# A change to a kernel

A Trainium2 kernel in Tile. Each change is traced through the code before it is run; then its result is given, and at the end why.

## The reference

~~~python
import numpy as np
import jax
import jax.numpy as jnp
def _softmax(x, axis=-1):
    return jax.nn.softmax(x, axis=axis)
def _gelu(x):
    return jax.nn.gelu(x, approximate=True)
def _silu(x):
    return jax.nn.silu(x)
def _sigmoid(x):
    return jax.nn.sigmoid(x)
def _layernorm(x, axis=-1, eps=1e-5):
    m = jnp.mean(x, axis=axis, keepdims=True)
    v = jnp.var(x, axis=axis, keepdims=True)
    return (x - m) / jnp.sqrt(v + eps)
def _scatter_add(tgt, idx, src, axis=0):
    return tgt.at[idx].add(src)
def _segment_sum(src, seg, n):
    return jax.ops.segment_sum(src, seg, n)
kernel_name = 'mk_adj_preln_d2_adj_512_b33270'
def setup_inputs(seed: int = 0):
    np.random.seed(seed)
    _w = jnp.asarray
    def _rec_inputs():
        import jax
        import jax.numpy as jnp
        _gk = jax.random.key(seed)
        x = -0.0005207 + 1.001 * jax.random.normal(jax.random.fold_in(_gk, 1), (4096, 512), jnp.float32)
        _a = jax.random.bernoulli(jax.random.fold_in(_gk, 2), 0.00195312, (4096, 4096))
        _a = jnp.logical_or(_a, jnp.swapaxes(_a, -1, -2))
        _a = jnp.logical_or(_a, jnp.eye(4096, dtype=bool))
        _af = _a.astype(jnp.float32)
        _af = _af * jax.random.uniform(jax.random.fold_in(_gk, 3), (4096, 4096), jnp.float32, 0.05, 1e+09)
        adj = _af
        return x, adj
    x, adj = _rec_inputs()
    def _L0_gnn_setup():
        import jax, jax.numpy as jnp
        import numpy as np
        N, IN_DIM, H, D = (4096, 512, 8, 64)
        NEG = -1000000000.0
        key = jax.random.key(seed)
        k1, k2, k3, k4, k5, k6 = jax.random.split(key, 6)
        data = jax.random.normal(k1, (N, IN_DIM), dtype=jnp.float32)
        r = jax.random.uniform(k2, (N, N), dtype=jnp.float32)
        connectivity = jnp.where(r < 0.05, 0.0, NEG).astype(jnp.float32)
        lim_w = float(np.sqrt(6.0 / (IN_DIM + H * D)))
        W = jax.random.uniform(k3, (H * D, IN_DIM), jnp.float32, -lim_w, lim_w)
        b = jnp.zeros((H * D,), jnp.float32)
        lim_p = float(np.sqrt(6.0 / (H * D + 1)))
        src_proj = jax.random.uniform(k4, (1, H, D), jnp.float32, -lim_p, lim_p)
        trg_proj = jax.random.uniform(k5, (1, H, D), jnp.float32, -lim_p, lim_p)
        return {'data': data, 'connectivity': connectivity, 'W': W, 'b': b, 'src_proj': src_proj, 'trg_proj': trg_proj}
    _L0_gnn_all = _L0_gnn_setup()
    _L0_gnn_in = {k: v for k, v in _L0_gnn_all.items() if k in ('W', 'b', 'src_proj', 'trg_proj', )}
    del _L0_gnn_all
    def _L1_gnn_setup():
        import jax, jax.numpy as jnp
        import numpy as np
        N = 4096
        INPUT_DIM = 512
        KEY_DIM = 64
        OUT_DIM = 512
        N_HEADS = 8
        def _xavier_normal(key, shape, gain):
            fan_in, fan_out = (shape[-2], shape[-1])
            std = gain * (2.0 / (fan_in + fan_out)) ** 0.5
            return jax.random.normal(key, shape, dtype=jnp.float32) * std
        key = jax.random.key(seed)
        kx, ka, kk, kq, kv, ko = jax.random.split(key, 6)
        gain = 2.0 ** 0.5
        node_matrix = jax.random.normal(kx, (N, INPUT_DIM), dtype=jnp.float32)
        adjacency_matrix = jax.random.randint(ka, (N, N), 0, 2).astype(jnp.float32)
        Wks = _xavier_normal(kk, (N_HEADS, INPUT_DIM, KEY_DIM), gain)
        Wqs = _xavier_normal(kq, (N_HEADS, INPUT_DIM, KEY_DIM), gain)
        Wvs = _xavier_normal(kv, (N_HEADS, INPUT_DIM, KEY_DIM), gain)
        Wo = _xavier_normal(ko, (N_HEADS, KEY_DIM, OUT_DIM), gain)
        return {'node_matrix': node_matrix, 'adjacency_matrix': adjacency_matrix, 'Wks': Wks, 'Wqs': Wqs, 'Wvs': Wvs, 'Wo': Wo}
    _L1_gnn_all = _L1_gnn_setup()
    _L1_gnn_in = {k: v for k, v in _L1_gnn_all.items() if k in ('Wks', 'Wqs', 'Wvs', 'Wo', )}
    del _L1_gnn_all
    return {
        "x": x,
        "adj": adj,
        "L0_gnn_W": _L0_gnn_in["W"],
        "L0_gnn_b": _L0_gnn_in["b"],
        "L0_gnn_src_proj": _L0_gnn_in["src_proj"],
        "L0_gnn_trg_proj": _L0_gnn_in["trg_proj"],
        "L1_gnn_Wks": _L1_gnn_in["Wks"],
        "L1_gnn_Wqs": _L1_gnn_in["Wqs"],
        "L1_gnn_Wvs": _L1_gnn_in["Wvs"],
        "L1_gnn_Wo": _L1_gnn_in["Wo"],
    }
def reference(x, adj, L0_gnn_W, L0_gnn_b, L0_gnn_src_proj, L0_gnn_trg_proj, L1_gnn_Wks, L1_gnn_Wqs, L1_gnn_Wvs, L1_gnn_Wo):
    import jax
    import jax.numpy as jnp
    def _L0_gnn_ref(data, connectivity, W, b, src_proj, trg_proj):
        import jax, jax.numpy as jnp
        import numpy as np
        N, IN_DIM, H, D = (4096, 512, 8, 64)
        NEG = -1000000000.0
        data1 = (data @ W.T + b).reshape(N, H, D)
        src = jnp.einsum('nhd,xhd->nh', data1, src_proj)
        trg = jnp.einsum('nhd,xhd->nh', data1, trg_proj)
        e = src.T[:, :, None] + trg.T[:, None, :]
        e = jnp.where(e >= 0, e, 0.01 * e)
        e = e + connectivity[None, :, :]
        scores = jax.nn.softmax(e, axis=-1)
        out = jnp.einsum('hnm,hmd->hnd', scores, data1.transpose(1, 0, 2))
        out = out.transpose(1, 0, 2).reshape(N, H * D)
        return out
    def _L1_gnn_ref(node_matrix, adjacency_matrix, Wks, Wqs, Wvs, Wo):
        import jax, jax.numpy as jnp
        import numpy as np
        N = 4096
        INPUT_DIM = 512
        KEY_DIM = 64
        OUT_DIM = 512
        N_HEADS = 8
        def _xavier_normal(key, shape, gain):
            fan_in, fan_out = (shape[-2], shape[-1])
            std = gain * (2.0 / (fan_in + fan_out)) ** 0.5
            return jax.random.normal(key, shape, dtype=jnp.float32) * std
        n = adjacency_matrix.shape[0]
        adj = jnp.maximum(adjacency_matrix, jnp.eye(n, dtype=adjacency_matrix.dtype))
        keys = jnp.einsum('nj,hjk->hnk', node_matrix, Wks)
        queries = jnp.einsum('nj,hjk->hnk', node_matrix, Wqs)
        values = jnp.einsum('nj,hjk->hnk', node_matrix, Wvs)
        key_dim = Wks.shape[-1]
        atts = jnp.einsum('hqk,hmk->hqm', queries, keys) / key_dim ** 0.5
        atts = atts - 1e+16 * (1.0 - adj)[None, :, :]
        atts = jax.nn.softmax(atts, axis=-1)
        return jnp.einsum('hqm,hmk,hko->qo', atts, values, Wo)
    h = jnp.maximum(_layernorm(x, axis=-1), 0.0)
    x = x + _L0_gnn_ref(h, adj, L0_gnn_W, L0_gnn_b, L0_gnn_src_proj, L0_gnn_trg_proj)
    h = jnp.maximum(_layernorm(x, axis=-1), 0.0)
    x = x + _L1_gnn_ref(h, adj, L1_gnn_Wks, L1_gnn_Wqs, L1_gnn_Wvs, L1_gnn_Wo)
    return x
_drawn_inputs = setup_inputs
def setup_inputs(seed=0):
    import zlib
    import numpy as np
    out = dict(_drawn_inputs(seed))
    spreads = {'L0_gnn_b': (0.0, 0.1)}
    factors = {}
    for name, (base, spread) in spreads.items():
        noise = np.random.default_rng([zlib.crc32(name.encode()), seed]).standard_normal(out[name].shape)
        drawn = base * np.exp(spread * noise) if base else spread * noise
        out[name] = jnp.asarray(drawn.astype(out[name].dtype))
    for name, factor in factors.items():
        out[name] = (out[name] * factor).astype(out[name].dtype)
    return out
~~~

## The kernel

This version passes the check below. Parts that the changes do not touch are left out, as marked.

~~~python
from collections import deque
from contextlib import ExitStack
import concourse.bass as bass
import concourse.tile as tile
from concourse import mybir
from concourse._compat import with_exitstack
from concourse.masks import make_identity
F32 = mybir.dt.float32
F32R = mybir.dt.float32r
BF16 = mybir.dt.bfloat16
I32 = mybir.dt.int32
AF = mybir.ActivationFunctionType
ALU = mybir.AluOpType
AX = mybir.AxisListType
PSUM = bass.MemoryType.PSUM
DRAM = bass.MemoryType.DRAM
P = 128
# ... lines 18 to 27 left out
class Background:
# ... lines 29 to 31 left out
    def add(self, gen):
        self.queue.append(gen)
# ... lines 34 to 41 left out
    def close(self):
        while self.open:
            self.step()
# ... lines 45 to 47 left out
class Later:
# ... lines 49 to 51 left out
    def add(self, lag, fn, *args):
        self.due.append((self.now + lag, fn, args))
        self.due = deque(sorted(self.due, key=lambda d: d[0]))
# ... lines 55 to 59 left out
    def flush(self):
        while self.due:
            _, fn, args = self.due.popleft()
            fn(*args)
# ... lines 64 to 78 left out
):
    nc = tc.nc
    N, DM = x.shape
    H, D = src_proj.shape[1:]
    HD = H * D
    NB = N // P
    KC = DM // P
    HC = HD // P
    W = 512
    RB = W // P
    NW = N // W
    GC = 8
    NG = NB // GC
    RPT = P // H
    assert DM == 512 and HD == 512 and D == 64 and N % 2048 == 0
    const = ctx.enter_context(tc.tile_pool(name="const", bufs=1))
    dram = ctx.enter_context(tc.tile_pool(name="dram", bufs=1, space=DRAM))
    ident = const.tile([P, P], F32, name="ident")
    make_identity(nc, ident)
    identb = const.tile([P, P], BF16, name="identb")
    nc.vector.tensor_copy(identb, ident)
    ones = const.tile([P, P], F32, name="ones")
    nc.gpsimd.memset(ones, 1.0)
    onesb = const.tile([P, P], BF16, name="onesb")
    nc.gpsimd.memset(onesb, 1.0)
    headb = const.tile([P, 32], BF16, name="headb")
# ... lines 105 to 114 stand in the diff
    nc.gpsimd.memset(nbound, -BOUND1)
    d1_d = dram.tile([P, NB, HD], F32, name="d1_d")
    v0_d = dram.tile([HC, P, NB, 2 * D], F32, name="v0_d")
    s_d = dram.tile([NB, P, H], F32, name="s_d")
    t_d = dram.tile([NB * H, P], F32, name="t_d")
    r_d = dram.tile([NB * H, P], F32, name="r_d")
    den_d = dram.tile([2, 4, W], F32, name="den_d")
    rec_d = dram.tile([2, 2, W], F32, name="rec_d")
    x1_d = dram.tile([N, DM], F32, name="x1_d")
    k_d = dram.tile([HC, NG, P, 2, GC // 2, 2 * P], F32, name="k_d")
    v1_d = dram.tile([HC, NG, P, GC, 2 * D], F32, name="v1_d")
    q_d = dram.tile([NW, HC, P, 2, W], F32, name="q_d")
    pen0_d = dram.tile([N // 512, P, 4, W], BF16, name="pen0_d")
    w1_d = dram.tile([3, 2, P, 2, KC, HD // 2], F32, name="w1_d")
    kg_d = dram.tile([P, HC, N], F32, name="kg_d")
    qg_d = dram.tile([P, HC, N], F32, name="qg_d")
    stat = ctx.enter_context(tc.tile_pool(name="stat", bufs=1))
    amax = stat.tile([P, NB], F32, name="amax")
    top = stat.tile([P, NB], F32, name="top")
    kn = stat.tile([P, NW], F32, name="kn")
    qn = stat.tile([P, NW], F32, name="qn")
    flags = stat.tile([P, 2], I32, name="flags")
    mvl = stat.tile([P, RB, 2], F32, name="mvl")
    px = ctx.enter_context(tc.tile_pool(name="mx1", bufs=1))
# ... lines 139 to 152 left out
    def normalizer(pool, xt, mv, rstd):
        nc.vector.reciprocal(rstd, rstd)
# ... lines 155 to 164 left out
    def tops(nb):
        blk = slice(nb * RB, (nb + 1) * RB)
        nc.vector.tensor_scalar(top[:, blk], amax[:, blk], 1.0, -1.0, ALU.max, ALU.add)
# ... lines 168 to 178 left out
    def penalty(diag, dst, sl, m, nb, r):
        rb = nb * RB + r
        if m == nb:
            diag = diag()
            nc.vector.tensor_max(diag, sl[:, bass.ts(r, P)], ident)
            nc.vector.tensor_scalar(diag, diag, 0.0, -1.0, ALU.max, ALU.add)
        nc.vector.tensor_scalar(sl, sl, 0.0, -1.0, ALU.max, ALU.add)
        if m == nb:
            nc.vector.tensor_copy(sl[:, bass.ts(r, P)], diag)
        nc.vector.tensor_scalar(dst, sl, BIG, top[:, rb : rb + 1], ALU.mult, ALU.subtract)
    def features(pc, pwn, pw, pb, pst, psm, prepare=None, logits=None):
# ... lines 190 to 194 left out
        if logits is not None:
            nc.scalar.activation(pw.tile([P, 1], F32, name="first"), eps, AF.Sqrt)
            tp = pst.tile([P, 512], F32, tag="tp", name="warm")
# ... lines 198 to 206 left out
        for kc in range(KC):
            tp = pst.tile([P, 512], F32, tag="tp", name="wtp")
            for c in range(HC):
                nc.tensor.transpose(tp[:, bass.ts(c, P)], wn[:, c, bass.ts(kc, P)], ident)
# ... lines 211 to 219 left out
        def turn(k):
            nb, j = divmod(k, RB)
            tp = pst.tile([P, 512], F32, tag="tp", name="htp")
            hn = hns.pop(k)
            for kc in range(KC):
                nc.tensor.transpose(tp[:, bass.ts(kc, P)], hn[:, bass.ts(kc, P)], ident)
            if j == 0 and nb + 1 < NW:
                load(nb + 1)
            if j == 2 and nb + 1 < NW:
# ... lines 229 to 238 left out
        for k in range(NB + 1):
            if k < NB:
# ... lines 241 to 251 left out
                for n, (a, w) in enumerate(((0, 0), (0, 1), (1, 0))):
# ... lines 253 to 267 left out
    at = [[] for _ in range(NW)]
    def masks(nb, ptp):
# ... lines 270 to 272 left out
        MB = N // 512
        last = None
# ... lines 275 to 284 left out
        for m in range(MB):
            nxt = load(m + 1) if m + 1 < MB else None
            for j in range(4):
                tp = ptp.tile([P, 512], F32, tag="tp", name="atp")
                for r in range(RB):
                    nc.tensor.transpose(tp[:, bass.ts(r, P)], sl[:, r, bass.ts(j, P)], ident)
                if nxt is not None:
                    exps(nxt, j)
                if last is not None:
                    (nc.vector.tensor_copy if len(at[nb]) % 6 == 5 else nc.scalar.copy)(*last)
                    at[nb].append(last[0])
                last = slots0[(nb * NB + 4 * m + j) % (NB + 1)], tp
                yield True
            sl = nxt
        nc.scalar.copy(*last)
        at[nb].append(last[0])
    def first_masks(pool, ptp):
        MB = N // 512
        parts = [pool.tile([P, MB], F32, name=f"mx{r}") for r in range(RB)]
        nmax = pool.tile([P, RB], F32, name="nmax0")
        for r in range(RB):
            for m in range(MB):
                a = slots0[4 * m + r]
                nc.sync.dma_start(a, adj[bass.ts(r, P), bass.ts(m, 512)])
                nc.vector.tensor_reduce(parts[r][:, m : m + 1], a, AX.X, ALU.max)
                yield
            nc.vector.tensor_reduce(amax[:, r : r + 1], parts[r], AX.X, ALU.max)
            nc.vector.tensor_scalar_mul(nmax[:, r : r + 1], amax[:, r : r + 1], -1.0)
        tops(0)
        for m in range(MB):
# ... lines 315 to 319 left out
            for j in range(4):
                tp = ptp.tile([P, 512], F32, tag="tp", name="atp")
                for r in range(RB):
                    nc.tensor.transpose(tp[:, bass.ts(r, P)], slots0[4 * m + r][:, bass.ts(j, P)], ident)
                tps.append(tp)
            for j, tp in enumerate(tps):
                nc.scalar.copy(slots0[4 * m + j], tp)
                at[0].append(slots0[4 * m + j])
# ... lines 328 to 332 left out
    with ExitStack() as s0:
# ... lines 334 to 339 left out
        plg = s0.enter_context(tc.tile_pool(name="p0l", bufs=1, space=PSUM))
# ... lines 341 to 345 left out
        state = {}
        def prepare(wn):
            rows = pc.tile([H, 2, HD], F32, name="rows")
            for s, proj in enumerate((src_proj, trg_proj)):
# ... lines 350 to 352 left out
            own = ident[:H, :H].unsqueeze(2).to_broadcast([H, H, D])
            for s in range(2):
                mine = rows[:, s, :].rearrange("p (h d) -> p h d", d=D)
                nc.vector.tensor_mul(mine, mine, own)
            tp = pst.tile([P, 512], F32, tag="tp", name="rtp")
            for c in range(HC):
                for s in range(2):
                    nc.tensor.transpose(
                        tp[:, (2 * c + s) * H : (2 * c + s + 1) * H], rows[:, s, bass.ts(c, P)], ident[:H, :H]
# ... lines 362 to 364 left out
            tp = pst.tile([P, 512], F32, tag="tp", name="wap")
            for kc in range(KC + 1):
                for c in range(HC):
                    lhsT = wn[:, c, bass.ts(kc, P)] if kc < KC else bcol[:, c : c + 1].to_broadcast([P, P])
# ... lines 369 to 375 left out
            nc.vector.tensor_reduce(
                fold, ident.rearrange("p (k a) -> p a k", a=2 * H), AX.X, ALU.add
            )
        def logits(k, hT):
            nb, j = divmod(k, RB)
            if j == 0:
                state["lp"] = plg.tile([P, W], F32, name="lp")
            lp = state["lp"]
            for kc in range(KC):
                r = 32 * kc
                nc.tensor.matmul(
                    lp[r : r + 32, bass.ts(j, P)], lhsT=wa[:, kc].rearrange("p t a -> p (t a)"),
                    rhs=hT[:, bass.ts(kc, P)], start=True, stop=True, tile_position=(0, r),
                )
            if j == RB - 1:
# ... lines 391 to 396 left out
                nc.vector.tensor_add(
                    logit[:, blk].rearrange("p r s h -> p r (s h)"),
                    lp[:, : RB * 2 * H].rearrange("p (r a) -> p r a", r=RB), ba.unsqueeze(1).to_broadcast([P, RB, 2 * H]),
# ... lines 400 to 403 left out
        def values0(nb, d1):
            blk = slice(nb * RB, (nb + 1) * RB)
            for r in range(RB):
                d1h = d1[:, r, :].rearrange("p (h d) -> p h d", d=D)
                nc.gpsimd.tensor_mul(
                    d1h, d1h, wexp[:, nb * RB + r, :].unsqueeze(2).to_broadcast([P, H, D])
                )
            for c in range(HC):
                nc.sync.dma_start(v0_d[c][:, blk, :], d1[:, :, bass.ts(c, 2 * D)])
        def spreads():
            ext = pc.tile([P, P], F32, name="ext")
            nc.gpsimd.memset(ext, 0.0)
            by_head = trg.rearrange("p rb h -> p h rb")
# ... lines 417 to 419 left out
            tp = pst.tile([P, 512], F32, tag="tp", name="etp")
            nc.tensor.transpose(tp[:, :P], ext, ident)
# ... lines 422 to 424 left out
            nc.vector.tensor_scalar_mul(ediag, ident, ecol)
            tp = pst.tile([P, 512], F32, tag="tp", name="ebp")
# ... lines 427 to 429 left out
            tmax = tb[:, :H].unsqueeze(1).to_broadcast([P, NB, H])
# ... lines 431 to 439 left out
            def rows_to(rows, dst):
                flat = rows.rearrange("p rb h -> p (rb h)")
                for k in range(NB // RPT):
                    tp = pst.tile([P, 512], F32, tag="tp", name="ttp")
                    nc.tensor.transpose(tp[:, :P], flat[:, bass.ts(k, P)], ident)
# ... lines 445 to 464 left out
            nc.sync.dma_start(s_d.rearrange("rb p h -> p rb h"), src)
        bg = Background()
        late = Later()
        bg.add(first_masks(pw, pst))
        bx = Background()
        bx.add(load_amax(1, pmx))
        for nb, j, d1 in features(pc, psl, pw, pb, pst, psm, prepare, logits):
            if j == RB - 1:
                late.add(1, values0, nb, d1)
# ... lines 474 to 478 left out
            late.step()
        late.flush()
# ... lines 481 to 495 left out
    def load_weights(dst, w, kc):
        nc.sync.dma_start(
            dst.rearrange("p (h d) -> p h d", d=D), (wks, wqs, wvs)[w][:, bass.ts(kc, P), :].rearrange("h p d -> p h d")
# ... lines 499 to 515 left out
    def projections(nb, x1t, pw, weights, ph, ptp, between=None, mv=None):
# ... lines 517 to 525 left out
        nc.vector.tensor_scalar(f, amax[:, blk], 1.0, 1.0 / D**0.5, ALU.is_le, ALU.mult)
# ... lines 527 to 531 left out
        for j in range(RB):
            tp = ptp.tile([P, 512], F32, tag="tp", name="h1tp")
            for kc in range(KC):
                nc.tensor.transpose(tp[:, bass.ts(kc, P)], hn[:, bass.ts(kc, P)], ident)
# ... lines 536 to 543 left out
        parts = [(n, a, w, kc) for n, (a, w) in enumerate(((0, 0), (0, 1), (1, 0))) for kc in range(KC)]
        mp = ptp.tile([P, 512], F32, tag="tp", name="mpf")
# ... lines 546 to 550 left out
        for kind in range(2):
            sq = pw.tile([P, HC, W], BF16, name="sq")
            for c in range(HC):
                mp = ptp.tile([P, 512], F32, tag="tp", name="mpk")
                for n, a, w, kc in parts:
# ... lines 556 to 570 left out
                if kind == 0:
                    g, cp = (nb * RB) // GC, ((nb * RB) % GC) // 2
                    kd = k_d[c, g, :, :, cp : cp + RB // 2, :]
                    parts_ = hl.bitcast(F32).rearrange("p t (k n) -> p t k n", n=2 * P)
                    nc.sync.dma_start(kd[:D], parts_[:D])
                    for t in range(2):
                        nc.sync.dma_start(kd[D:, 1 - t], parts_[D:, t])
# ... lines 578 to 582 left out
            np_ = ptp.tile([P, 512], F32, tag="tp", name="mpn")
            for c in range(HC):
                r = 32 * c
                nc.tensor.matmul(
                    np_[r : r + 32, :], lhsT=headb, rhs=sq[:, c, :], start=True, stop=True, tile_position=(0, r)
# ... lines 588 to 594 left out
        for half in range(2):
            for j in range(RB):
                mp = ptp.tile([P, 512], F32, tag="tp", name="mpv")[:, : HD // 2]
                for n, a, w, kc in parts:
# ... lines 599 to 612 left out
    def denominators(pool, dsb, slot):
        nc.sync.dma_start(den_d[slot], dsb[0:P:32, :])
# ... lines 615 to 617 left out
    def reciprocals(pool, dn, slot, rb):
        rc = pool.tile([P, 8], F32, name="rc")
        nc.vector.tensor_add(rc, dn[:, 0, :], dn[:, 1, :])
        nc.vector.reciprocal(rc, rc)
        nc.sync.dma_start(rec_d[slot].rearrange("i (a b) -> (i a) b", b=8), rc)
        for i in range(2):
            nc.sync.dma_start(rb[i * D : (i + 1) * D, :], rec_d[slot][i].partition_broadcast(D))
        return rb
    def layer0():
        with ExitStack() as s:
# ... lines 628 to 631 left out
            pu = s.enter_context(tc.tile_pool(name="f0u", bufs=8))
# ... lines 633 to 638 left out
            po = s.enter_context(tc.tile_pool(name="f0o", bufs=2, space=PSUM))
            pd = s.enter_context(tc.tile_pool(name="f0d", bufs=1, space=PSUM))
            fin = Background()
            pj = Background()
            late = Later()
            def store(nb, c, x1t):
                cols = bass.ts(c, 2 * D)
                nc.sync.dma_start(rows_of(x1_d, nb)[:, :, cols], x1t[:, :, cols])
            def finish_by_rows(osb, dsb, x1t):
                dt = ptp.tile([P, 512], F32, tag="tp", name="dtp")
                for r in range(RB):
                    nc.tensor.transpose(dt[:, bass.ts(r, P)], dsb[:, bass.ts(r, P)], ident)
                tp = ptp.tile([P, 512], F32, tag="tp", name="otp")
                for r in range(RB):
                    nc.tensor.transpose(tp[:, bass.ts(r, P)], osb[:, bass.ts(r, P)], ident)
                rc = pe.tile([P, RB, 2], F32, name="rcr")
                parts = dt.rearrange("p (r k i e) -> p r k i e", r=RB, k=2, i=2)
                nc.vector.tensor_copy(rc, parts[:, :, 0, :, 0])
                nc.vector.tensor_add(rc, rc, parts[:, :, 1, :, 0])
                nc.vector.reciprocal(rc, rc)
                cols = x1t[:, :, bass.ts(HC - 1, 2 * D)]
                o4 = osb.rearrange("p (r i d) -> p r i d", r=RB, i=2)
                nc.vector.tensor_mul(
                    o4, tp.rearrange("p (r i d) -> p r i d", r=RB, i=2), rc.unsqueeze(3).to_broadcast([P, RB, 2, D])
                )
                nc.vector.tensor_add(cols, cols, osb.rearrange("p (r i) -> p r i", r=RB))
                store(NW - 1, HC - 1, x1t)
# ... lines 666 to 670 left out
            def finish(nb, c, osb, dsb, x1t):
                if nb == NW - 1 and c == HC - 1:
                    finish_by_rows(osb, dsb, x1t)
                    return
                dn = denominators(pe, dsb, c % 2)
                yield
                yield
                rec = reciprocals(pe, dn, c % 2, dsb)
                yield
                yield
                nc.vector.tensor_mul(osb, osb, rec)
                yield
                tp = ptp.tile([P, 512], F32, tag="tp", name="otp")
                for r in range(RB):
                    nc.tensor.transpose(tp[:, bass.ts(r, P)], osb[:, bass.ts(r, P)], ident)
                yield True
                cols = x1t[:, :, bass.ts(c, 2 * D)]
                nc.vector.tensor_add(cols, cols, tp.rearrange("p (r i) -> p r i", r=RB))
                if nb == NW - 1:
                    store(nb, c, x1t)
                elif c == HC - 1:
                    nc.sync.dma_start(rows_of(x1_d, nb), x1t)
                    if nb + 1 < NW:
                        pj.add(projections(nb, x1t, pw, lambda k: weights(pwt, k), ph, ptp))
                yield
            def row_factors(nb, c):
                rbt = []
                for i in range(2):
                    t = pr.tile([P, W], F32, name="rbt")
                    nc.sync.dma_start(
                        t.rearrange("p (rb n) -> p rb n", n=P),
                        r_d.rearrange("(rb h) n -> h rb n", h=H)[2 * c + i, nb * RB : (nb + 1) * RB, :]
                        .partition_broadcast(P),
                    )
                    rbt.append(t)
# ... lines 706 to 717 left out
            def values(o, vt, m, ps):
                for i in range(2):
                    nc.tensor.matmul(
                        o[i * D : (i + 1) * D, :], lhsT=vt[:, m % 4, i * D : (i + 1) * D], rhs=ps[i],
                        start=(m == 0), stop=(m == NB - 1),
                    )
            def singles(d, c, m, ps0, ps, last):
                for k in range(2):
                    for i in range(2):
                        r = 64 * k + 32 * i
                        tc.keep_in_program_order(nc.tensor.matmul(
                            d[r : r + 32, :], lhsT=wexp[:, m - 1 + k, 2 * c + i : 2 * c + i + 1].to_broadcast([P, 32]),
                            rhs=(ps0, ps)[k][i], start=False, stop=last, tile_position=(0, r),
                        ))
            def presums(c, m, us, ps0, ps):
                for i in range(2):
                    presum(us[i][1], 2 * c + i, m, ps0[i], ps[i])
            def presum(dst, h, m, p0, p1):
                u = pu.tile([P, W], F32, name="u")
                nc.scalar.mul(u, p0, wratio[:, m // 2, h : h + 1])
                nc.gpsimd.tensor_add(u, u, p1)
                dst.append(u)
            def sums(d, c, us, last):
                for (mm, i), u in us:
                    r = 64 * (mm // 2 % 2) + 32 * i
                    tc.keep_in_program_order(nc.tensor.matmul(
                        d[r : r + 32, :], lhsT=wexp[:, mm, 2 * c + i : 2 * c + i + 1].to_broadcast([P, 32]),
                        rhs=u[0], start=(mm < 4), stop=last, tile_position=(0, r),
                    ))
            def close(nb, c, o, d, x1t):
                osb = pe.tile([P, W], F32, name="osb")
                nc.scalar.copy(osb, o)
                dsb = pe.tile([P, W], F32, name="dsb")
                nc.scalar.copy(dsb, d)
                fin.add(finish(nb, c, osb, dsb, x1t))
            mx = Background()
            pj.add(split_weights(pw))
            pen = Background()
            pen.add(first_penalties(psl))
            rbt = row_factors(0, 0)
            rbp = [to_psum(rbt[0])]
            steps = [(nb, c, m) for nb in range(NW) for c in range(HC) for m in range(NB)]
            ready = deque()
            nxt, us, slow = None, [], False
            for t in range(len(steps) + SKEW):
                if t < len(steps):
# ... lines 764 to 773 left out
                    ready.append((p0, off))
# ... lines 775 to 779 left out
                if m == 0:
                    rb1 = rb1n
                    o = po.tile([P, W], F32, name="o")
# ... lines 783 to 786 left out
                    if c == HC - 1:
                        pj.close()
                if m % 4 == 0:
                    vt = pv.tile([P, 4, 2 * D], F32, name="vt")
# ... lines 791 to 795 left out
                if off:
                    late.add(LATE, values, o, vt, m, ps)
# ... lines 798 to 801 left out
                elif slow or off:
                    late.add(LATE, singles, d, c, m, ps0, ps, False)
                elif False:
                    late.add(1, singles, d, c, m, ps0, ps, False)
                elif nb == NW - 1 and c == HC - 1 and m >= NB - 4:
                    late.add(6, singles, d, c, m, ps0, ps, m == NB - 1)
                else:
                    us += [((m, i), []) for i in range(2)]
                    presums(c, m, us[-2:], ps0, ps)
                if m % 4 == 3:
                    late.add(6, sums, d, c, us, m == NB - 1)
                    us = []
                if m == NB - 1:
                    late.add(6, close, nb, c, o, d, x1t)
                if m % 3 == 0:
                    fin.step()
                if (m % 7 in (0, 2, 5) if nb < NW - 1 else m % 7 in (0, 2, 5)) and (c < HC - 1 or nb == NW - 1):
# ... lines 819 to 821 left out
                if (nb == NW - 1 or nb == NW - 2 and c < 2) and m % 3 == 2:
                    pen.step()
                    if c == 1 and m == NB - 1:
                        pen.close()
                if c == HC - 2 and m == NB - 10:
                    mx.drain()
                    if nb + 1 < NW:
# ... lines 829 to 835 left out
                if m == NB - 1 and c == HC - 1 and 2 <= nb + 2 < NW:
                    mx.add(load_amax(nb + 2, pmx))
                late.step()
            late.flush()
# ... lines 840 to 842 left out
    def layer0_general():
# ... lines 844 to 852 left out
        with ExitStack() as s:
            pk = s.enter_context(tc.tile_pool(name="g0k", bufs=1))
            pa = s.enter_context(tc.tile_pool(name="g0a", bufs=1))
# ... lines 856 to 859 left out
            po = s.enter_context(tc.tile_pool(name="g0o", bufs=2, space=PSUM))
            for g in range(2):
                v = pk.tile([P, NB, HD // 2], F32, name="v")
                nc.sync.dma_start(v, d1_d[:, :, bass.ts(g, HD // 2)])
                with tc.For_i(0, NB, 1) as rb:
                    a = pa.tile([P, N], F32, name="a")
                    nc.sync.dma_start(a, adj[bass.ds(rb * P, P), :])
                    sc = psb.tile([P, 1, H], F32, name="sc")
                    nc.sync.dma_start(sc, s_d[bass.ds(rb, 1), :, :].rearrange("r p h -> p r h"))
                    xt = psb.tile([P, DM // 2], F32, name="xt")
                    nc.sync.dma_start(xt, x[bass.ds(rb * P, P), bass.ts(g, DM // 2)])
                    for h in range(g * H // 2, (g + 1) * H // 2):
# ... lines 872 to 874 left out
                        nc.sync.dma_start(
                            t.rearrange("p (rb n) -> p rb n", n=P),
                            t_d.rearrange("(rb h) n -> h rb n", h=H)[h].partition_broadcast(P),
                        )
                        for f in range(2):
# ... lines 880 to 882 left out
                            nc.vector.tensor_tensor_reduce(
                                out=th, in0=th, in1=a[:, bass.ts(f, HALF)], scale=-1.0, scalar=FMAX,
                                op0=ALU.add, op1=ALU.min, accum_out=nm2[:, f : f + 1],
# ... lines 886 to 891 left out
                        o = po.tile([P, D], F32, name="go")
                        for q in range(N // 512):
                            tr = ptr.tile([P, 512], F32, name="tr")
                            for j in range(4):
                                nc.tensor.transpose(tr[:, bass.ts(j, P)], t[:, bass.ds(q * 512 + j * P, P)], ident)
                            pT = pp.tile([P, 512], F32, name="pT")
                            nc.scalar.copy(pT, tr)
                            for j in range(4):
                                mb = q * 4 + j
                                nc.tensor.matmul(
                                    o, lhsT=pT[:, bass.ts(j, P)], rhs=v[:, mb, bass.ts(h - g * H // 2, D)],
# ... lines 903 to 905 left out
                        nc.vector.tensor_reduce(den, sm2, AX.X, ALU.add)
                        nc.vector.reciprocal(den, den)
                        cols = xt[:, bass.ts(h - g * H // 2, D)]
                        nc.vector.scalar_tensor_tensor(cols, o, den, cols, ALU.mult, ALU.add)
                    nc.sync.dma_start(x1_d[bass.ds(rb * P, P), bass.ts(g, DM // 2)], xt)
            mx = s.enter_context(tc.tile_pool(name="g0mx", bufs=2))
            for nb in range(2, NW):
# ... lines 913 to 919 left out
        with ExitStack() as s:
# ... lines 921 to 924 left out
            for nb in range(NW):
                x1t = x1s[nb % 2]
                nc.sync.dma_start(x1t, rows_of(x1_d, nb))
                if nb == NW - 1:
# ... lines 929 to 938 left out
    l0.close()
    pdm = ctx.enter_context(tc.tile_pool(name="l1d", bufs=1))
    MB = N // 512
# ... lines 942 to 944 left out
    vts = [pdm.tile([P, GC, 2 * D], F32, name=f"vt{k}") for k in range(2)]
    qts = [pdm.tile([P, 2, 2, W], F32R, name=f"qt{k}") for k in range(2)]
    def load_queries(k):
        nb, c = divmod(k, HC)
        for half in range(2):
            nc.sync.dma_start(
                qts[k % 2][half * D : (half + 1) * D].bitcast(F32), q_d[nb, c].rearrange("(i d) t n -> d i t n", i=2)
            )
    def load_group(k):
        c, g = divmod(k % (HC * NG), NG)
        for part in range(2):
            nc.sync.dma_start(
                kts[k % 2][part * D : (part + 1) * D].bitcast(F32),
# ... lines 958 to 960 left out
    with ExitStack() as s:
# ... lines 962 to 967 left out
        def guard():
# ... lines 969 to 974 left out
            nc.vector.tensor_scalar(ok, km, BOUND1 * BOUND1 * D, None, ALU.is_le)
# ... lines 976 to 990 left out
        for _ in projections(NW - 1, x1s[(NW - 1) % 2], pw, fetch, ph, ptp, guard, mvl):
            pass
    def layer1():
        with ExitStack() as s:
# ... lines 995 to 999 left out
            pa = s.enter_context(tc.tile_pool(name="f1at", bufs=1))
            pu = s.enter_context(tc.tile_pool(name="f1u", bufs=8))
            pc = s.enter_context(tc.tile_pool(name="f1c", bufs=1))
            wot = pc.tile([P, 2, HC, DM], F32R, name="wot")
            psc = s.enter_context(tc.tile_pool(name="f1sc", bufs=2, space=PSUM))
            po = s.enter_context(tc.tile_pool(name="f1o", bufs=2, space=PSUM))
            pd = s.enter_context(tc.tile_pool(name="f1dn", bufs=1, space=PSUM))
            ptp = s.enter_context(tc.tile_pool(name="f1tp", bufs=1, space=PSUM))
            bg = Background()
            late = Later()
# ... lines 1010 to 1021 left out
                    nc.scalar.copy(wot[:, 0, c, :], wf)
                    nc.vector.tensor_sub(wot[:, 1, c, :], wf, wot[:, 0, c, :].bitcast(F32))
                    yield
            bg.add(output_weights())
            def penalties(nb):
                dm.append([])
                sbs = {}
                def natural(m, r):
                    if r == 0:
                        sbs[m] = psb.tile([P, RB, 512], BF16, name="sb")
                    sl = psl.tile([P, 512], F32, name="sl1")
                    nc.sync.dma_start(sl, adj[bass.ts(nb * RB + r, P), bass.ts(m, 512)])
                    penalty(
                        lambda: psl.tile([P, P], F32, name="diag", bufs=1), sbs[m][:, r, :], sl, m, nb, r
                    )
                def turned(m, r):
                    if r == 0:
                        dm[nb].append(slots1[(nb * MB + m) % len(slots1)])
                    nc.sync.dma_start(dm[nb][m][:, :, bass.ts(r, P)], sbs[m][:, r, :], transpose=True)
                for m in range(MB):
                    for r in range(RB):
                        natural(m, r)
                        yield
                        turned(m, r)
                        yield
# ... lines 1047 to 1057 stand in the diff
                    return
                dn = denominators(pe, dsb, c % 2)
                yield
                yield
                rec = reciprocals(pe, dn, c % 2, dsb)
                yield
                yield
                nc.vector.tensor_mul(osb, osb, rec)
                yield
                yield
                nc.scalar.copy(att[:, 0, c, :], osb)
                nc.vector.tensor_sub(att[:, 1, c, :], osb, att[:, 0, c, :].bitcast(F32))
                yield
            def output(nb, att):
                for j in range(RB):
                    xt = pe.tile([P, DM], F32, name="xo", bufs=2)
                    nc.sync.dma_start(xt, x1_d[bass.ts(nb * RB + j, P), :])
                    tp = ptp.tile([P, 512], F32, tag="tp", name="wtp1")
                    parts = [(c, a, w) for c in range(HC) for a, w in ((0, 1), (1, 0), (0, 0))]
                    for n, (c, a, w) in enumerate(parts):
                        nc.tensor.matmul(
                            tp, lhsT=att[:, a, c, bass.ts(j, P)], rhs=wot[:, w, c, :],
                            start=(n == 0), stop=(n == len(parts) - 1),
                        )
                    nc.vector.tensor_add(xt, xt, tp)
                    nc.sync.dma_start(out[bass.ts(nb * RB + j, P), :], xt)
                    yield
            def output_last(att, cs, js):
                if "acc" not in state:
                    state["acc"] = [psc.tile([P, 2, W], F32, name="sc1") for _ in range(2)]
                    state["xs"] = [pu.tile([P, 2, W], F32, name="u") for _ in range(2)]
                    for k, t in enumerate(state["xs"]):
                        rows = x1_d[bass.ts((NW - 1) * 2 + k, 2 * P), :]
                        nc.sync.dma_start(t, rows.rearrange("(j p) d -> p j d", p=P))
                for j in js:
                    for c in cs:
                        for n, (a, w) in enumerate(((0, 1), (1, 0), (0, 0))):
                            nc.tensor.matmul(
                                state["acc"][j // 2][:, j % 2, :], lhsT=att[:, a, c, bass.ts(j, P)], rhs=wot[:, w, c, :],
                                start=(n == c == 0), stop=(n == 2 and c == HC - 1),
                            )
                    if HC - 1 in cs:
                        xt = state["xs"][j // 2][:, j % 2, :]
                        nc.vector.tensor_add(xt, xt, state["acc"][j // 2][:, j % 2, :])
                        nc.sync.dma_start(out[bass.ts((NW - 1) * RB + j, P), :], xt)
            NP = NB // 2
            state = {}
            def scores(nb, c, cp):
                kc, kg = nb * HC + c, (nb * HC + c) * NG + cp // (GC // 2)
                l = cp % (GC // 2)
                if cp == 0 and kc > 0:
                    load_queries(kc)
                if l == 0 and kg > 1:
                    load_group(kg)
                qt, kt, vt = qts[kc % 2], kts[kg % 2], vts[kg % 2]
                es = []
                for k in range(2):
                    sc = psc.tile([P, 2, W], F32, name="sc1")
                    for i in range(2):
                        rows = bass.ts(i, D)
                        nc.tensor.matmul(
                            sc[:, i, :], lhsT=kt[rows, i, l, bass.ts(k, P)], rhs=qt[rows, i, 1, :],
                            start=True, stop=False, tile_position=(i * D, 0),
                        )
                    for i in range(2):
                        nc.tensor.matmul(
                            sc[:, i, :], lhsT=kt[:, i, l, bass.ts(k, P)], rhs=qt[:, i, 0, :], start=False, stop=True
                        )
                    e = e_slots[(((nb * HC + c) * NP + cp) * 2 + k) % len(e_slots)]
                    pen = dm[nb][cp // 2][:, 2 * (cp % 2) + k, :]
# ... lines 1128 to 1144 stand in the diff
                    state["att"] = pa.tile([P, 2, HC, W], F32R, name="att")
                state["osb"] = pe.tile([P, W], F32, name="osb1")
                nc.scalar.copy(state["osb"], o)
                if nb == NW - 1 and c == HC - 1:
                    output_last(state["att"], range(HC - 1), range(RB // 2))
            def close(nb, c, d):
                osb = state["osb"]
                dsb = pe.tile([P, W], F32, name="dsb1")
                nc.scalar.copy(dsb, d)
                bg.add(finish(nb, c, osb, dsb, state["att"]))
                if nb == NW - 1 and c == HC - 1:
                    output_last(state["att"], range(HC - 1), range(RB // 2, RB))
                elif c == HC - 1:
                    bg.add(output(nb, state["att"]))
            def values(nb, c, cp, vt, es):
                if cp == 0:
                    state["o"] = po.tile([P, W], F32, name="o1")
                    state["d"] = pd.tile([P, W], F32, name="d1n")
                    state["us"], state["four"] = [], []
                o, d = state["o"], state["d"]
                l = cp % (GC // 2)
                for k in range(2):
                    for i in range(2):
                        nc.tensor.matmul(
                            o[i * D : (i + 1) * D, :], lhsT=vt[:, 2 * l + k, i * D : (i + 1) * D],
                            rhs=es[k][:, i, :],
# ... lines 1171 to 1188 stand in the diff
            for nb in range(NW):
                nxt = penalties(nb + 1) if nb + 1 < NW else None
                for c in range(HC):
                    for cp in range(NP):
                        sc = scores(nb, c, cp)
                        if pending is not None:
                            values(*pending)
                        pending = sc
                        bg.step()
                        late.step()
                        if nxt is not None:
                            next(nxt, None)
                if nxt is not None:
                    for _ in nxt:
                        pass
            values(*pending)
            late.flush()
            bg.drain()
    def layer1_general():
        CH = 1024
        NCH = N // CH
        with ExitStack() as s2:
            pc = s2.enter_context(tc.tile_pool(name="g1c", bufs=1))
            pw = s2.enter_context(tc.tile_pool(name="g1w", bufs=1))
            pb = s2.enter_context(tc.tile_pool(name="g1b", bufs=1))
# ... lines 1214 to 1216 left out
            for k in range(2):
# ... lines 1218 to 1220 left out
                ws.append(wt)
            for nb in range(NW):
# ... lines 1223 to 1226 left out
                for j in range(RB):
                    tp = pst.tile([P, KC, P], F32, name="gtp")
                    hn = hns(j)
                    for kc in range(KC):
                        nc.tensor.transpose(tp[:, kc, :], hn[:, bass.ts(kc, P)], ident)
                    nc.scalar.activation(hT[:, :, bass.ts(j, P)], tp, AF.Relu)
                for c in range(HC):
                    for w, dst, scale in ((ws[0], kg_d, 1.0), (ws[1], qg_d, -1.0 / D**0.5)):
# ... lines 1235 to 1243 left out
        with ExitStack() as s:
# ... lines 1245 to 1247 left out
            psc = s.enter_context(tc.tile_pool(name="g1sc", bufs=2, space=PSUM))
            ptr = s.enter_context(tc.tile_pool(name="g1tr", bufs=2, space=PSUM))
            po = s.enter_context(tc.tile_pool(name="g1o", bufs=2, space=PSUM))
# ... lines 1251 to 1253 left out
            with tc.For_i(0, NB, 1) as rb:
                pen = pk.tile([P, N], F32, name="pen")
                nc.sync.dma_start(pen, adj[bass.ds(rb * P, P), :])
                blk = psb.tile([P, P], F32, name="eblk")
                nc.sync.dma_start(blk, adj[bass.ds(rb * P, P), bass.ds(rb * P, P)])
                nc.vector.tensor_max(blk, blk, ident)
                nc.sync.dma_start(pen_d[:, :], pen)
                nc.sync.dma_start(pen_d[:, bass.ds(rb * P, P)], blk)
                nc.sync.dma_start(pen, pen_d)
                nc.vector.tensor_scalar(pen, pen, 0.0, -1.0, ALU.max, ALU.add)
                nc.vector.tensor_scalar_mul(pen, pen, -BIG)
                qT = psb.tile([P, HC, P], F32, name="qT")
                nc.sync.dma_start(qT, qg_d[:, :, bass.ds(rb * P, P)])
                xt = psb.tile([P, DM], F32, name="gxo")
                nc.sync.dma_start(xt, x1_d[bass.ds(rb * P, P), :])
                att = psb.tile([P, HD], F32, name="gatt")
                for h in range(H):
                    c0, r0 = h // 2, (h % 2) * D
                    if h % 2 == 0:
                        kT = pk.tile([P, N], F32, name="kT")
                        nc.sync.dma_start(kT, kg_d[:, c0, :])
                        vv = [t.rearrange("p r d -> p (r d)").rearrange("p (c d) -> p c d", d=2 * D) for t in x1s]
# ... lines 1276 to 1283 left out
                    for c in range(NCH):
                        sc = psc.tile([P, CH], F32, name="gsc")
                        for j in range(CH // 512):
                            nc.tensor.matmul(
                                sc[:, bass.ts(j, 512)], lhsT=qT[r0 : r0 + D, c0, :],
                                rhs=kT[r0 : r0 + D, bass.ds(c * CH + j * 512, 512)],
                                start=True, stop=True,
                            )
                        nc.vector.tensor_tensor_reduce(
                            out=t[:, bass.ts(c, CH)], in0=sc, in1=pen[:, bass.ts(c, CH)], scale=1.0, scalar=FMAX,
                            op0=ALU.add, op1=ALU.min, accum_out=nm4[:, c : c + 1],
# ... lines 1295 to 1302 left out
                    o = po.tile([P, 512], F32, tag="o", name="go1")
                    for q in range(N // 512):
                        tr = ptr.tile([P, 512], F32, tag="tr", name="gtr")
                        for j in range(4):
                            nc.tensor.transpose(tr[:, bass.ts(j, P)], t[:, bass.ds(q * 512 + j * P, P)], ident)
                        pT = pp.tile([P, 512], F32, name="gpT")
                        nc.scalar.copy(pT, tr)
                        for j in range(4):
                            mb = q * 4 + j
                            nc.tensor.matmul(
                                o[:, :D], lhsT=pT[:, bass.ts(j, P)], rhs=vv[mb // (NB // 2)][:, mb % (NB // 2), bass.ts(h % 2, D)],
# ... lines 1314 to 1316 left out
                    nc.vector.tensor_reduce(den, sm4, AX.X, ALU.add)
                    nc.vector.reciprocal(den, den)
                    nc.vector.tensor_scalar_mul(att[:, bass.ts(h, D)], o[:, :D], den)
                tr = ptr.tile([P, 512], F32, tag="tr", name="gatr")
                for c in range(HC):
                    nc.tensor.transpose(tr[:, bass.ts(c, P)], att[:, bass.ts(c, P)], ident)
                aT = pp.tile([P, HD], F32, name="gaT")
                nc.scalar.copy(aT, tr)
                o = po.tile([P, 512], F32, tag="o", name="goo")
# ... lines 1326 to 1330 left out
                nc.sync.dma_start(out[bass.ds(rb * P, P), :], xt)
# ... lines 1332 to 1341 left out
def kernel(**inputs):
# ... lines 1343 to 1349 left out
    for name in _INS:
        a = _np.ascontiguousarray(inputs[name])
        arrays[f"in_{name}_dram"] = a
        args.append(nc.dram_tensor(f"in_{name}_dram", a.shape, _mybir.dt.from_np(a.dtype), kind="ExternalInput").ap())
    shape = tuple(inputs["x"].shape)
    args.append(nc.dram_tensor("out_0_dram", shape, F32, kind="ExternalOutput").ap())
# ... lines 1356 to 1359 left out
~~~

## The check

Each version is built for the chip and then run in the instruction-level simulator with its race detector on. The run must end, and the outputs must be finite and agree with the reference within bounds. A version can fail by a data race, a semaphore race, a deadlock, NaN or inf, wrong values, a read of memory that it has not written, or a refusal by the build. The simulator fills memory that was never written with NaN and refuses most reads of bytes that still belong to an earlier tile. Tile gives a tile its slot at its first write; tiles of one tag take their slots in the order in which the code first writes them, while other ready work may be reordered; a deadlock over slots is found when the kernel is built.

## Change 1, to the kernel above

~~~diff
--- before.py
+++ after.py
@@ -105,10 +105,6 @@
     nc.gpsimd.memset(headb, 0.0)
     for i in range(2):
         nc.gpsimd.memset(headb[i * D : (i + 1) * D, i * 16 : (i + 1) * 16], 1.0)
-    pick = const.tile([P, P], F32, name="pick")
-    nc.gpsimd.memset(pick, 0.0)
-    for k in range(4):
-        nc.gpsimd.memset(pick[32 * k : 32 * k + 1, (k % 2) * D : (k % 2 + 1) * D], 1.0)
     eps = const.tile([P, 1], F32, name="eps")
     nc.gpsimd.memset(eps, EPS)
     nbound = const.tile([P, 1], F32, name="nbound")
@@ -1047,11 +1043,23 @@
             def finish(nb, c, osb, dsb, att):
                 if nb == NW - 1 and c == HC - 1:
                     tp = ptp.tile([P, 512], F32, tag="tp", name="dtp")
-                    nc.tensor.matmul(tp, lhsT=pick, rhs=dsb, start=True, stop=True)
+                    for j in range(RB):
+                        nc.tensor.transpose(tp[:, bass.ts(j, P)], dsb[:, bass.ts(j, P)], ident)
+                    rc = pe.tile([P, RB, 2], F32, name="rcr")
+                    parts = tp.rearrange("p (r k i e) -> p r k i e", r=RB, k=2, i=2)
+                    nc.vector.tensor_copy(rc, parts[:, :, 0, :, 0])
+                    nc.vector.tensor_add(rc, rc, parts[:, :, 1, :, 0])
+                    nc.vector.reciprocal(rc, rc)
+                    rb = po.tile([P, W], F32, name="o1")
+                    for j in range(RB):
+                        for i in range(2):
+                            nc.tensor.matmul(
+                                rb[i * D : (i + 1) * D, bass.ts(j, P)], lhsT=rc[:, j, i : i + 1].to_broadcast([P, D]),
+                                rhs=ident, start=True, stop=True,
+                            )
                     for j in range(RB):
                         q = bass.ts(j, P)
-                        nc.vector.reciprocal(dsb[:, q], tp[:, q])
-                        nc.vector.tensor_mul(osb[:, q], osb[:, q], dsb[:, q])
+                        nc.vector.tensor_mul(osb[:, q], osb[:, q], rb[:, q])
                         nc.scalar.copy(att[:, 0, c, q], osb[:, q])
                         nc.vector.tensor_sub(att[:, 1, c, q], osb[:, q], att[:, 0, c, q].bitcast(F32))
                         output_last(att, (HC - 1,), (j,))
@@ -1128,17 +1136,19 @@
                     nc.vector.tensor_add(e, sc, pen.unsqueeze(1).to_broadcast([P, 2, W]))
                     nc.scalar.activation(e, e, AF.Exp, bias=nbound)
                     es.append(e)
-                u = pu.tile([P, 2, W], F32, name="u")
-                nc.gpsimd.tensor_add(u, es[0], es[1])
-                es.append(u)
+                if not (nb == NW - 1 and c == HC - 1 and cp == NP - 1):
+                    u = pu.tile([P, 2, W], F32, name="u")
+                    nc.gpsimd.tensor_add(u, es[0], es[1])
+                    es.append(u)
                 return nb, c, cp, vt, es
             def join(eng, a, b):
                 tc.keep_in_program_order(eng.tensor_add(a, a, b))
-            def sums(d, four):
-                for r, u in four:
+            def sums(d, four, first=True, last=True):
+                for k, u in enumerate(four):
+                    r = 32 * k
                     tc.keep_in_program_order(nc.tensor.matmul(
                         d[r : r + 32, :], lhsT=ones[:, :32], rhs=u,
-                        start=True, stop=True, tile_position=(0, r),
+                        start=first, stop=last, tile_position=(0, r),
                     ))
             def evacuate(nb, c, o):
                 if c == 0:
@@ -1171,18 +1181,26 @@
                             start=(cp == 0 and k == 0), stop=(cp == NP - 1 and k == 1),
                         )
                 us = state["us"]
+                heads = lambda t: [t[:, i, :] for i in range(2)]
+                if nb == NW - 1 and c == HC - 1 and cp == NP - 1:
+                    late.flush()
+                    evacuate(nb, c, o)
+                    sums(d, heads(us[0]) + heads(us[8]), True, False)
+                    sums(d, heads(us[12]) + heads(us[14]), False, False)
+                    sums(d, heads(es[0]) + heads(es[1]), False, True)
+                    close(nb, c, d)
+                    return
                 us.append(es[2])
+                last = nb == NW - 1 and c == HC - 1 and cp >= NP // 2
                 if cp % 2 == 1:
                     late.add(2, join, nc.vector, us[-2], us[-1])
-                last = nb == NW - 1 and c == HC - 1 and cp >= NP // 2
                 if cp % 4 == 3:
                     late.add(4, join, nc.vector if last else nc.gpsimd, us[-4], us[-2])
                 if cp % 8 == 7:
-                    late.add(6, join, nc.vector if last else nc.gpsimd, us[-8], us[-4])
-                    state["four"] += [(64 * (cp // 8 % 2) + 32 * i, us[-8][:, i, :]) for i in range(2)]
+                    late.add(6, join, nc.gpsimd, us[-8], us[-4])
+                    state["four"] += heads(us[-8])
                 if cp == NP - 1:
                     late.add(8, sums, d, state["four"])
-                if cp == NP - 1:
                     late.add(1, evacuate, nb, c, o)
                     late.add(8, close, nb, c, d)
             pending = None
~~~

### Trace

1. Hunks in diff order.
 - `pick` (const SBUF, F32 [128,128]) and its memsets go.
 - In `finish`, the last-block branch swaps the `pick` matmul for four transposes of `dsb` into `tp`, a `rcr` tile in `pe`, and eight matmuls into a new `po` tile named `o1`.
 - `scores` skips `u` for the final trip.
 - `sums` takes `first`/`last` and derives `r = 32 * k`.
 - `values` gets a closing branch for the final trip. The `cp % 8 == 7` join is always on gpsimd, and `four` now holds plain views.

2. Constants: N=4096, so NB=32, NP=16, NW=8, HC=4, RB=4, D=64, W=512. The only printed user of `pick` was the replaced matmul. The left-out lines show no other, so the removal closes here.

3. Ordinary trips through `sums`. At cp=7 `heads(us[-8])` gives us[0] for i=0,1; at cp=15 it gives us[8] for i=0,1. `enumerate` yields r=0,32,64,96. The old rows were 64*(cp//8%2)+32*i, giving 0,32 and then 64,96, so they are identical. Defaults `first=True, last=True` reproduce the old flags. The list is passed by reference and is complete at cp=15 before the lag-8 call.

4. Does the final trip count every key pair exactly once? Entering cp=15, `us` has 15 entries, 0 to 14. Joins already added are:
 - odd cp: us[0]+=us[1] through us[12]+=us[13];
 - cp=3, 7, 11: us[0]+=us[2], us[4]+=us[6], us[8]+=us[10];
 - cp=7: us[0]+=us[4].
 So us[0] covers 0–7, us[8] covers 8–11, us[12] covers 12–13, us[14] covers 14, and es[0], es[1] are the halves of pair 15. The three `sums` calls take exactly these. `es[2]` is absent on this trip, and the branch returns before `us.append(es[2])`. Nothing is missed or doubled.

5. Are the joins traced before those sums? `late.flush()` precedes them and would pop anything still pending; cp=11's level-two join has lag 4 from cp 11 and cp=13's join has lag 2 from cp 13, so the loop's `late.step()` has run both before the last `values(*pending)`. The call to `values` comes from the loop tail, not from inside `late`, so no re-entry occurs. Tile then orders the reads of us[0], us[8] and us[12] behind the writes.

6. Does the accumulation in `d` survive three calls? Call one has start=True on rows 0, 32, 64, 96, each a separate 32-partition quadrant. The Trainium skill's PSUM page states that a first_mm clears bits only in the bank for the quadrants written, so no start clears a neighbour. Calls two and three have start=False and add to the same columns 0–511. Row k carries head k%2: 0→h0, 32→h1, 64→h0, 96→h1; `heads(a) + heads(b)` keeps that parity. `keep_in_program_order` wraps each matmul on PE. The partial sums agree.

7. Slots of `pu` (8 of `u`). The final branch holds us[0], us[8], us[12], us[14] until sums, and `output_last` inside `evacuate` first writes two more `u` tiles, `xs`. Are these blocked? The joins that last read 9, 10, 11 and 13 have already been issued, so they free. Four live plus two makes six of eight, and one `u` fewer is created. The pool must hand out any free slot, because us[0] outlives eight later tiles in every head. No cycle forms.

8. Ordering of `evacuate` against `att`. `output_last(att, range(3), range(2))` reads att for c=2. The c=2 close is added at lag 8 during cp=0 of c=3, so its finish gets about eight bg steps before the loop ends, and it needs seven to write att. This position matches the earlier program, where evacuate was also traced before `bg.drain()`. `acc` uses the two `sc1` slots, which release after the last score adds, already traced in `scores`.

9. PSUM in `finish`. Banks: psc 2 tiles × 2 banks = 4, po 2, pd 1, ptp 1, total 8. Would `rb` need a ninth? It carries name `o1`, the same name given to `state["o"]`, whose assignment target has no variable name; `sc1` and `u` in `output_last` share likewise. It therefore takes the slot of c=2's `o`, evacuated long before, or of the final `o`, copied by `nc.scalar.copy`. No new bank arises.

10. Transposed denominators: `tp[p, j*128+r] = dsb[r, j*128+p]`. The rearrange splits 128 as k=2, i=2, e=32, so k=0,e=0 selects r=0,32 and k=1 selects r=64,96. Copy then add gives h_i's total for query j*128+p; the add has one PSUM input, satisfying the skill's VectorE limit of one PSUM tensor. All 128 rows of `dsb` are written, since `sums` filled four 32-row strips and the copy takes the tile. `rcr` is 32 bytes per partition, and it is written before reading.

11. Broadcast matmuls: out[i*64+d, j*128+n] = sum_p rc[p,j,i]*ident[p,n] = rc[n,j,i]. That is what `osb` row i*64+d, column j*128+n must be multiplied by. Operands are F32 both; lhsT is [128,64] with a zero step, as wexp's broadcast is [128,32]. Outputs start at partitions 0 and 64. Each j uses start=True in one bank: does it erase earlier columns? Only bits are cleared, the data stay, and nothing accumulates afterwards. All of [128,512] gets written: 2 halves × 4 column blocks.

12. Engines on `rb`: VectorE reads begin after the eight PE writes, tied through Tile's tile tracking and same-bank serialization. `osb` is SBUF, so `tensor_mul` has a single PSUM input. `dsb` is only read by the transposes. `output_last(att, (3,), (j,))` then runs as before, with att[:, :, 3, q] written for that j.

13. Remaining: the cp=7 join on gpsimd is what `last=False` chose already, since `last` needs cp ≥ 8; cp=15 of the final head no longer reaches it. Gpsimd touches SBUF tiles only. `close` stays after `evacuate`, so `state["osb"]` is the final head's.

14. Forecast: no fault follows from the printed lines. The riskiest new access is the three-call accumulation in `d`, closed by start=True only in the first call and distinct quadrants per `r = 32 * k`. Second is the `rb` slot, closed by the shared name `o1`. The version is expected to pass.

Verdict before the run: it passes the check (chance of passing: 88 in 100).

### Result

The version passed the check.

## Why change 1 passed

A near version produced NaN or inf:

~~~text
NonfiniteError: rcr_38420 has 768 nonfinite elements, 9.375%
~~~

From that version to this one:

~~~diff
--- before.py
+++ after.py
@@ -1184,5 +1184,7 @@
                 heads = lambda t: [t[:, i, :] for i in range(2)]
                 if nb == NW - 1 and c == HC - 1 and cp == NP - 1:
+                    late.flush()
                     evacuate(nb, c, o)
+                    sums(d, heads(us[0]) + heads(us[8]), True, False)
                     sums(d, heads(us[12]) + heads(us[14]), False, False)
                     sums(d, heads(es[0]) + heads(es[1]), False, True)
@@ -1195,7 +1197,5 @@
                 if cp % 4 == 3:
                     late.add(4, join, nc.vector if last else nc.gpsimd, us[-4], us[-2])
-                if last and cp == NP - 4:
-                    late.add(2, sums, d, heads(us[0]) + heads(us[8]), True, False)
-                elif cp % 8 == 7:
+                if cp % 8 == 7:
                     late.add(6, join, nc.gpsimd, us[-8], us[-4])
                     state["four"] += heads(us[-8])
~~~

The easiest place to break was the order of the joins against the new denominator matmuls. `us[8]` covers key pairs 8 to 11 only after `late.add(4, join, ...)` from cp=11 has run, and `us[12]` covers 12 and 13 only after the lag-2 join from cp=13. In the passing version `sums(d, heads(us[0]) + heads(us[8]), True, False)` is traced in the final trip, after every join has run, so Tile orders the reads behind those writes.

The near version queued that sum with `late.add(2, sums, ...)` at cp=12, due 14. The cp=11 join was due 15, and `Later` sorts by due time, so the sum read `us[8]` without pairs 10 and 11. The cp=13 join, also due 15, had no flush before `us[12]` was summed; whether it had run depends on lines left out.

The rule comes from the code. In the reference, `1e+16 * (1.0 - adj)` with weights up to 1e9 leaves nearly all mass on one key, so a missed pair likely gives a zero denominator, and `nc.vector.reciprocal(rc, rc)` gives the nonfinite `rcr`. The message's 768 at 9.375% implies 8192 elements, while `[P, RB, 2]` has 1024; this stays unexplained.

The trace in hindsight. The forecast was right. Step 5 decided it: the cp=11 and cp=13 joins run before the sums, and for the cp=11 join that is what the near version lacked. Step 4's count of pairs recounts correctly: 8 + 4 + 2 + 1 + 1 = 16.



Step 8 rested on the left-out `Later` and `Background` stepping: seven `bg` steps are needed and about eight were estimated, a thin margin. Steps 7 and 9 rested on guesses about free-slot choice and the shared name `o1`. The pass settles that the `att` read, the `u` slots and the PSUM space work; no chip run is shown.

To carry over. When a reduction tree with delayed joins is cut short for a last trip, compare the due time of each sum with the due time of every join that feeds its operand, and look for a flush before an immediate read.
